# A change to a kernel

A Trainium2 kernel in raw Bass. Each change is traced through the code before it is run; then its result is given, and at the end why.

## The inputs

The reference program's inputs, by name, type and shape:

~~~text
dense_ctx: float32 [512, 16]
ids: int32 [512, 32]
tbl_0: float32 [1250, 32]
tbl_1: float32 [125000, 32]
tbl_2: float32 [125000, 32]
tbl_3: float32 [125000, 32]
tbl_4: float32 [12500, 32]
tbl_5: float32 [12500, 32]
tbl_6: float32 [1250, 32]
tbl_7: float32 [1250, 32]
tbl_8: float32 [125000, 32]
tbl_9: float32 [12500, 32]
tbl_10: float32 [12500, 32]
tbl_11: float32 [125000, 32]
tbl_12: float32 [12500, 32]
tbl_13: float32 [1000, 32]
tbl_14: float32 [125000, 32]
tbl_15: float32 [1000, 32]
tbl_16: float32 [12500, 32]
tbl_17: float32 [125000, 32]
tbl_18: float32 [1000, 32]
tbl_19: float32 [12500, 32]
tbl_20: float32 [1000, 32]
tbl_21: float32 [1000, 32]
tbl_22: float32 [1000, 32]
tbl_23: float32 [1000, 32]
tbl_24: float32 [1250, 32]
tbl_25: float32 [1000, 32]
tbl_26: float32 [1250, 32]
tbl_27: float32 [1000, 32]
tbl_28: float32 [1000, 32]
tbl_29: float32 [1000, 32]
tbl_30: float32 [1250, 32]
tbl_31: float32 [1250, 32]
W_top1: float32 [272, 512]
b_top1: float32 [512]
W_top2: float32 [512, 256]
b_top2: float32 [256]
W_top3: float32 [256, 1]
L0_rec_filter_0: float32 [1, 1024, 128]
L0_rec_filter_1: float32 [1, 4096, 128]
~~~

## The kernel

This version passes the check below.

~~~python
from contextlib import ExitStack
import numpy as np
import concourse.bass as bass
from concourse import mybir
F32 = mybir.dt.float32
F32R = mybir.dt.float32r
I32 = mybir.dt.int32
U32 = mybir.dt.uint32
ALU = mybir.AluOpType
ACT = mybir.ActivationFunctionType
AX = mybir.AxisListType
B, F, D, N, DENSE = 512, 32, 32, 128, 16
TOP1, TOP2 = 512, 256
STACK = 64 + DENSE + 1
TOP_LOADS = 6
P = 128
BT = P // D
GB = 16
DT = P // GB
TILES = B // BT
TG = 4
GROUPS = TILES // TG
COLS = TG * P
KP = 5
SH = P // F
BANK = 512
HB = BANK // N
NK = F // HB
RING = 6
SLOTS = 3
BUFS = 3
LASTK = KP - 1
WHOLE = 1
SPLIT = KP - WHOLE
WARM_UP = 10
FIRST_ROWS = SLOTS * TG
PICKS = {"first": 0, 0: 1, 1: 2, 2: 3, 3: 4, 4: 5}
PICK_ORDER = (4, 0, 1, 2, 3)
W1_LOADS = 4
ACT_BANKS = ((0, 1, 3, 5, 6),) * TG
DVE_BANKS = tuple(tuple(k for k in range(NK) if k not in a) for a in ACT_BANKS)
FOLD = 6
FOLD_LAST = (10, 10, 10, 8)
HALVES = 2
def signals(banks, g, u, k):
    if k < 0:
        g, u, k = (g, u - 1, k + NK) if u else (g.plus(-1), TG - 1, k + NK)
    return g.times(sum(map(len, banks)), sum(map(len, banks[:u])) + sum(x <= k for x in banks[u]))
class Group:
    def __init__(self, i, r):
        self.i, self.r = (i if 0 <= r < SLOTS else i + r // SLOTS), r % SLOTS
    def plus(self, n):
        return Group(self.i, self.r + n)
    def times(self, k, add=0):
        return self.i * (SLOTS * k) + (self.r * k + add)
    def uses(self, k):
        return self.i * k + k
def wait(engine, semaphore, value):
    if not isinstance(value, int) or value > 0:
        engine.wait_ge(semaphore, value)
def over_groups(engine, body):
    body(Group(0, 0), 0)
    body(Group(0, 1), 1)
    loops = (GROUPS - 2) // SLOTS - 1
    with engine.Fori(0, loops) as i:
        for r in range(2, 2 + SLOTS):
            body(Group(i, r), None)
    for g in range(2 + SLOTS * loops, GROUPS):
        body(Group(g // SLOTS, g % SLOTS), g)
LAST = Group((GROUPS - 1) // SLOTS, (GROUPS - 1) % SLOTS)
def tower(nc, ids, bounds, copy_of, ones_of_b, picks, table, dense_x, dense_w, w0a, w0b, w1, wt1, wt2, bt2, wt3, y):
    ctx = ExitStack()
    with ctx:
        def sb(name, shape, dt=F32):
            return ctx.enter_context(nc.sbuf_tensor(name, shape, dt))
        def sem(name):
            return ctx.enter_context(nc.semaphore(name))
        et = nc.dram_tensor("et_scratch", [2 * F, B * D], F32, kind="Internal").ap()
        ids_sb = sb("ids_sb", [P, TILES], I32)
        idf = sb("idf", [P, TILES])
        neg = sb("neg", [P, TILES])
        bounds_sb = sb("bounds_sb", [P, 3])
        rows = sb("rows", [P, TILES + TG], U32)
        rows_now = sb("rows_now", [P, SLOTS, TG], U32)
        gat = sb("gat", [P, SLOTS, TG * D])
        es = sb("es", [P, SLOTS, TG, F])
        first = sb("first", [P, COLS])
        second = sb("second", [P, KP, COLS])
        z = sb("z", [P, KP, COLS])
        z_hi = sb("z_hi", [P, KP, COLS], F32R)
        z_lo = sb("z_lo", [P, KP, COLS], F32R)
        copy_sb = sb("copy_sb", [P, 2])
        picks_sb = sb("picks_sb", [P, BT, 2, P + P // 2])
        c_both = sb("c_both", [P, SLOTS, 2 * COLS], F32R)
        w0_sum = sb("w0_sum", [P, KP, N])
        w0_hi = sb("w0_hi", [P, KP, N], F32R)
        w0_lo = sb("w0_lo", [P, KP, N], F32R)
        w1_hi = sb("w1_hi", [P, F, N], F32R)
        w1_lo = sb("w1_lo", [P, F, N], F32R)
        prod = sb("prod", [P, BUFS, F // 2, N, 2])
        csum = sb("csum", [P, SLOTS, N, TG])
        c1_parts = sb("c1_parts", [P, N, TG])
        c1 = sb("c1", [P, SLOTS, N])
        ones_b = sb("ones_b", [P, GB])
        h0 = sb("h0", [P, B])
        dense_x_sb = sb("dense_x_sb", [STACK, B])
        dense_w_sb = sb("dense_w_sb", [STACK, TOP1])
        dense_x_r = sb("dense_x_r", [STACK, B], F32R)
        dense_w_r = sb("dense_w_r", [STACK, TOP1], F32R)
        h0_hi = sb("h0_hi", [P, B], F32R)
        h0_lo = sb("h0_lo", [P, B], F32R)
        h1 = sb("h1", [P, B])
        c1_end = sb("c1_end", [P, TG, N])
        wt1_sb = sb("wt1_sb", [P, 2, TOP1])
        wt1_hi = sb("wt1_hi", [P, 2, TOP1], F32R)
        wt1_lo = sb("wt1_lo", [P, 2, TOP1], F32R)
        wt2_hi = sb("wt2_hi", [P, TOP1 // P, TOP2], F32R)
        wt2_lo = sb("wt2_lo", [P, TOP1 // P, TOP2], F32R)
        wt2_sb = sb("wt2_sb", [P, TOP1 // P, TOP2])
        bt2_sb = sb("bt2_sb", [P, TOP2 // P])
        wt3_sb = sb("wt3_sb", [P, TOP2 // P])
        y_sb = sb("y_sb", [1, B])
        w1_raw, w0_raw = (prod[:, b, :, :, :].rearrange("p a n t -> p (a n t)").rearrange("p (h n) -> p h n", n=N)
                          for b in (2, 1))
        c_hi, c_lo = c_both[:, :, 0:COLS], c_both[:, :, COLS:2 * COLS]
        w0a_sb = w0_raw[:, 0:KP, :]
        w0b_sb = w0_raw[:, KP:2 * KP, :]
        a1_hi, a1_lo = (x[:, 0:TOP1 // P * HB, :].rearrange("p (k h) n -> p k (h n)", h=HB) for x in (w1_hi, w1_lo))
        a2 = second[:, 0:2, :]
        h1_hi, h1_lo = z_hi[:, 3, :], z_lo[:, 3, :]
        ps_y = ctx.enter_context(nc.psum_tensor("ps_y", [P, RING, BANK], F32))
        ps_c = ctx.enter_context(nc.psum_tensor("ps_c", [P, COLS], F32))
        ps_h1 = ctx.enter_context(nc.psum_tensor("ps_h1", [P, B], F32))
        ids_in = sem("ids_in")
        w0_in = sem("w0_in")
        w1_in = [sem(f"w1_in{n}") for n in range(W1_LOADS)]
        top_in = sem("top_in")
        rows_step = sem("rows_step")
        rows_past = sem("rows_past")
        w_ready = sem("w_ready")
        w1_hi_ready = sem("w1_hi_ready")
        w1_lo_ready = sem("w1_lo_ready")
        picks_zeroed = sem("picks_zeroed")
        picks_in = sem("picks_in")
        picked = sem("picked")
        first_copied = sem("first_copied")
        w0_step = sem("w0_step")
        ones_in = sem("ones_in")
        rows_staged = sem("rows_staged")
        pool_passed = sem("pool_passed")
        sp_passed = sem("sp_passed")
        gathered = [sem(f"gathered{s}") for s in range(SLOTS)]
        et_written = sem("et_written")
        pairs_in = [sem(f"pairs_in{k}") for k in range(KP)]
        es_ready = sem("es_ready")
        z_ready = sem("z_ready")
        z_hi_ready = sem("z_hi_ready")
        z_lo_ready = sem("z_lo_ready")
        l0_done = sem("l0_done")
        c_hi_ready = sem("c_hi_ready")
        c_lo_ready = sem("c_lo_ready")
        first_c_hi = sem("first_c_hi")
        first_c_lo = sem("first_c_lo")
        h0_done = sem("h0_done")
        y_ready = sem("y_ready")
        act_scaled = sem("act_scaled")
        dve_scaled = sem("dve_scaled")
        folded = sem("folded")
        reduced = sem("reduced")
        parts_rectified = sem("parts_rectified")
        c1_ready = sem("c1_ready")
        h1_done = sem("h1_done")
        end_rectified = sem("end_rectified")
        h1_hi_ready = sem("h1_hi_ready")
        h1_ready = sem("h1_ready")
        stacked_rest = sem("stacked_rest")
        h1_lo_ready = sem("h1_lo_ready")
        last_h1_lo = sem("last_h1_lo")
        top_hi_ready = sem("top_hi_ready")
        top_lo_ready = sem("top_lo_ready")
        a1_hi_ready = sem("a1_hi_ready")
        a1_lo_ready = sem("a1_lo_ready")
        mm_top = sem("mm_top")
        act_top = sem("act_top")
        dve_top = sem("dve_top")
        y_out = sem("y_out")
        block = ctx.enter_context(nc.Block())
        def buffer_of(g, u):
            return (TG * g.r + u) % BUFS
        def before(g, u, n=1):
            return (g, u - n) if u >= n else (g.plus(-1), u + TG - n)
        def fields_folded(g, u):
            return FOLD_LAST[u] if isinstance(g.i, int) and g.times(1) == GROUPS - 1 else FOLD
        def bank_of(g, u, k):
            return (NK * (TG * g.r + u) + k) % RING
        free = [ps_y[:, bank_of(LAST, TG - 1, k), :] for k in range(NK - RING, NK)]
        ps_a1, ps_a2, ps_out = [ps_c[:, :]] + free[:3], free[3:5], free[5]
        early, late = slice(0, GB * (GROUPS - 1)), slice(GB * (GROUPS - 1), B)
        @block.sync
        def _(sp):
            sp.dma_start(ids_sb[:, :], ids).then_inc(ids_in, 16)
            sp.dma_start(bounds_sb[:, :], bounds).then_inc(ids_in, 16)
            def filters(n):
                fields = slice(n * F // W1_LOADS, (n + 1) * F // W1_LOADS)
                sp.dma_start(w1_raw[:, fields, :], w1[:, fields, :]).then_inc(w1_in[n], 16)
            filters(0)
            sp.dma_start(w0a_sb, w0a).then_inc(w0_in, 16)
            sp.dma_start(w0b_sb, w0b).then_inc(w0_in, 16)
            sp.dma_start(copy_sb[:, :], copy_of).then_inc(w0_in, 16)
            sp.wait_ge(picks_zeroed, 1)
            for q in range(BT):
                sp.dma_start(picks_sb[q * F:(q + 1) * F, q, :, :], picks).then_inc(picks_in, 16)
            sp.dma_start(ones_b[:, :], ones_of_b).then_inc(ones_in, 16)
            sp.wait_ge(gathered[0], 16 * TG)
            for n in range(1, W1_LOADS):
                filters(n)
            def stage(g):
                sp.dma_start(rows_now[:, g.r, :], rows[:, bass.ds(g.times(TG), TG)]).then_inc(rows_staged, 16)
            def pairs(g, following=False):
                cols = g.times(COLS)
                sp.wait_ge(gathered[g.r], g.uses(16 * TG))
                sp.sem_inc(sp_passed, 1)
                if following:
                    stage(g.plus(1))
                for copy in range(2):
                    here = et[copy * F:(copy + 1) * F, bass.ds(cols, COLS)].rearrange("f (b c) -> b f c", b=BT)
                    sp.dma_start(here, gat[:, g.r, :]).then_inc(et_written, 16)
                sp.wait_ge(et_written, g.times(32))
                sp.sem_inc(sp_passed, 1)
                wait(sp, z_ready, g.times(KP))
                sp.sem_inc(sp_passed, 1)
                row = B * D
                lead = et[0:1, bass.ds(cols, COLS)]
                def shifted(rows_on, step):
                    return bass.AP(tensor=lead.tensor, offset=lead.offset + rows_on * row,
                                   ap=[[row, F], [step, SH], [1, COLS]])
                sp.dma_start(first[:, :], shifted(0, 0)).then_inc(pairs_in[0], 16)
                for k in range(KP):
                    sp.dma_start(second[:, k, :], shifted(SH * k, row if k < LASTK else 0)).then_inc(pairs_in[k], 16)
            for g in range(1, SLOTS):
                pairs(Group(0, g))
            sp.wait_ge(rows_step, 10)
            sp.wait_ge(rows_past, 1)
            stage(Group(0, SLOTS))
            sp.dma_start(wt1_sb[:, :, :], wt1[0:2 * P, :].rearrange("(k p) n -> p k n", p=P)).then_inc(top_in, 16)
            sp.dma_start(dense_w_sb[:, :], dense_w).then_inc(top_in, 16)
            sp.dma_start(wt2_sb[:, :, :], wt2.rearrange("(k p) n -> p k n", p=P)).then_inc(top_in, 16)
            sp.dma_start(wt3_sb[:, :], wt3).then_inc(top_in, 16)
            sp.dma_start(bt2_sb[:, :], bt2).then_inc(top_in, 16)
            sp.dma_start(dense_x_sb[:, :], dense_x).then_inc(top_in, 16)
            def body(g, number):
                if number is None or number + SLOTS < GROUPS:
                    pairs(g.plus(SLOTS), number is None or number + SLOTS + 1 < GROUPS)
            over_groups(sp, body)
            sp.wait_ge(act_top, 2)
            sp.dma_start(y, y_sb[:, :]).then_inc(y_out, 16)
            sp.wait_ge(y_out, 16)
        @block.gpsimd
        def _(pool):
            def gather(g, tiles):
                if 0 in tiles:
                    pool.wait_ge(es_ready, g.times(1, 1 - SLOTS))
                    wait(pool, et_written, g.times(32, -32 * SLOTS))
                    pool.wait_ge(rows_staged, g.times(16, 16 * (1 - SLOTS)))
                    pool.sem_inc(pool_passed, 1)
                for u in tiles:
                    pool.indirect_dma_start(
                        out=gat[:, g.r, u * D:(u + 1) * D], out_offset=None, in_=table,
                        in_offset=bass.IndirectOffsetOnAxis(ap=rows_now[:, g.r, u:u + 1], axis=0),
                    ).then_inc(gathered[g.r], 16)
            def split_z(g, k):
                pool.wait_ge(z_hi_ready, g.times(SPLIT, k + 1 - WHOLE))
                wait(pool, l0_done, g.times(1))
                nc.gpsimd.tensor_tensor(z_lo[:, k, :], z[:, k, :], z_hi[:, k, :].bitcast(F32),
                                        ALU.subtract).then_inc(z_lo_ready, 1)
            def multiply(g, k):
                pool.wait_ge(pairs_in[k], g.times(32 if k == 0 else 16))
                if k < WHOLE:
                    wait(pool, l0_done, g.times(1))
                else:
                    wait(pool, z_lo_ready, g.times(SPLIT, k + 1 - KP))
                nc.gpsimd.tensor_tensor(z[:, k, :], first[:, :], second[:, k, :], ALU.mult).then_inc(z_ready, 1)
            def fold(g, u):
                count = fields_folded(g, u)
                last_bank = (2 * count - 1) // HB
                pool.wait_ge(act_scaled, signals(ACT_BANKS, g, u, last_bank))
                pool.wait_ge(dve_scaled, signals(DVE_BANKS, g, u, last_bank))
                buf = buffer_of(g, u)
                low, high = prod[:, buf, 0:count // 2, :, :], prod[:, buf, count // 2:count, :, :]
                nc.gpsimd.tensor_tensor(high, high, low, ALU.add).then_inc(folded, 1)
            def stack_rest(rounded, whole, at):
                nc.gpsimd.tensor_tensor(rounded[at, :], whole[at, :], rounded[at, :].bitcast(F32),
                                        ALU.subtract).then_inc(stacked_rest, 1)
            nc.gpsimd.memset(picks_sb[:, :, :, :], 0.0).then_inc(picks_zeroed, 1)
            pool.wait_ge(rows_step, 5)
            for n in range(FIRST_ROWS):
                pool.indirect_dma_start(
                    out=gat[:, n // TG, n % TG * D:(n % TG + 1) * D], out_offset=None, in_=table,
                    in_offset=bass.IndirectOffsetOnAxis(ap=rows[:, n:n + 1], axis=0),
                ).then_inc(gathered[n // TG], 16)
            Z_AT_FIRST = {0: ((1, 0), (1, 1), (1, 2)), 1: ((1, 3), (1, 4)), 3: ((2, 0),)}
            Z_LO_AT_FIRST = {1: (1,), 2: (2, 3, 4)}
            Z_AT = {0: ((1, 1), (1, 2), (1, 3)), 1: ((1, 4),), 3: ((2, 0),)}
            Z_LO_AT = {1: (1, 2), 2: (3, 4)}
            def body(g, number):
                more = number is None or number + 1 < GROUPS
                for u in range(TG):
                    products = (Z_AT_FIRST if number == 0 else Z_AT).get(u, ())
                    splits = (Z_LO_AT_FIRST if number == 0 else Z_LO_AT).get(u, ()) if more else ()
                    for n in range(max(len(products), len(splits))):
                        if n < len(products) and (number is None or number + products[n][0] < GROUPS):
                            multiply(g.plus(products[n][0]), products[n][1])
                        if n < len(splits):
                            split_z(g.plus(1), splits[n])
                    if u >= 2 and (number is None or number + SLOTS < GROUPS):
                        gather(g.plus(SLOTS), ((0,), (1, 2, 3))[u - 2])
                    fold(g, u)
                    if (number, u) == (GROUPS - 3, 2):
                        pool.wait_ge(top_in, TOP_LOADS * 16)
                        nc.gpsimd.tensor_copy(wt1_hi[:, :, :], wt1_sb[:, :, :]).then_inc(top_hi_ready, 1)
                    if (number, u) == (GROUPS - 3, 3):
                        pool.wait_ge(top_hi_ready, 1)
                        nc.gpsimd.tensor_tensor(wt1_lo[:, :, :], wt1_sb[:, :, :], wt1_hi[:, :, :].bitcast(F32),
                                                ALU.subtract).then_inc(top_lo_ready, 1)
                    if (number, u) == (GROUPS - 2, 1):
                        nc.gpsimd.tensor_copy(wt2_hi[:, :, :], wt2_sb[:, :, :]).then_inc(top_hi_ready, 1)
                    if (number, u) == (GROUPS - 2, 2):
                        pool.wait_ge(top_hi_ready, 2)
                        nc.gpsimd.tensor_tensor(wt2_lo[:, :, :], wt2_sb[:, :, :], wt2_hi[:, :, :].bitcast(F32),
                                                ALU.subtract).then_inc(top_lo_ready, 1)
                    if (number, u) == (GROUPS - 2, 3):
                        nc.gpsimd.tensor_copy(dense_x_r[:, :], dense_x_sb[:, :]).then_inc(top_hi_ready, 1)
                        nc.gpsimd.tensor_copy(dense_w_r[:, :], dense_w_sb[:, :]).then_inc(top_hi_ready, 1)
                    if (number, u) == (GROUPS - 1, 0):
                        pool.wait_ge(top_hi_ready, 4)
                        pool.wait_ge(folded, LAST.times(TG, 1))
                        stack_rest(dense_x_r, dense_x_sb, slice(32, 32 + DENSE))
                        pool.wait_ge(stacked_rest, 1)
                        stack_rest(dense_w_r, dense_w_sb, slice(64, STACK))
                        pool.wait_ge(stacked_rest, 2)
                    if (number, u) == (GROUPS - 1, 1):
                        pool.wait_ge(h0_done, GROUPS)
                        nc.gpsimd.tensor_copy(h0_hi[:, :], h0[:, :]).then_inc(top_hi_ready, 1)
                        pool.wait_ge(top_hi_ready, 5)
                        nc.gpsimd.tensor_tensor(h0_lo[:, :], h0[:, :], h0_hi[:, :].bitcast(F32),
                                                ALU.subtract).then_inc(top_lo_ready, 1)
            over_groups(pool, body)
            pool.wait_ge(h1_ready, 1)
            pool.wait_ge(h1_hi_ready, 1)
            nc.gpsimd.tensor_tensor(h1_lo[:, early], h1[:, early], h1_hi[:, early].bitcast(F32),
                                    ALU.subtract).then_inc(h1_lo_ready, 1)
        @block.scalar
        def _(act):
            def split_z(g, k):
                act.wait_ge(z_ready, g.times(KP, k + 1))
                wait(act, l0_done, g.times(1))
                nc.scalar.activation(z_hi[:, k, :], z[:, k, :], ACT.Copy,
                                     scale=copy_sb[:, 0:1] if k == LASTK else 1.0).then_inc(z_hi_ready, 1)
            def rectify_first(tiles, hi_ready):
                act.wait_ge(l0_done, 1)
                cols = slice(tiles.start * P, tiles.stop * P)
                nc.scalar.activation(c_hi[:, 0, cols], ps_c[:, cols], ACT.Relu).then_inc(hi_ready, 1)
            def rectify_hi(g):
                act.wait_ge(l0_done, g.times(1, 1))
                if not isinstance(g.i, int) or g.i > 0:
                    act.wait_ge(h0_done, g.times(1, 1 - SLOTS))
                nc.scalar.activation(c_hi[:, g.r, :], ps_c[:, :], ACT.Relu).then_inc(c_hi_ready, 1)
            def rectify_parts(g):
                act.wait_ge(reduced, g.times(TG * HALVES, TG * HALVES))
                wait(act, c1_ready, g.times(1))
                nc.scalar.activation(c1_parts[:, :, :], csum[:, g.r, :, :], ACT.Relu).then_inc(parts_rectified, 1)
            def rectify_end(u):
                act.wait_ge(reduced, LAST.times(TG * HALVES, (u + 1) * HALVES))
                nc.scalar.activation(c1_end[:, u, :], csum[:, LAST.r, :, u], ACT.Relu).then_inc(end_rectified, 1)
            def scale(g, u, k):
                if k == ACT_BANKS[u][0]:
                    if u == 0:
                        act.wait_ge(es_ready, g.times(1, 1))
                    wait(act, reduced, g.times(TG * HALVES, (u + 1 - BUFS) * HALVES))
                act.wait_ge(y_ready, g.times(TG * NK, u * NK + k + 1))
                for j in range(HB):
                    h = HB * k + j
                    last = nc.scalar.activation(prod[:, buffer_of(g, u), h // 2, :, h % 2],
                                                ps_y[:, bank_of(g, u, k), j * N:(j + 1) * N], ACT.Copy,
                                                scale=es[:, g.r, u, h:h + 1])
                last.then_inc(act_scaled, 1)
            def round_w1(banks):
                for k in banks:
                    act.wait_ge(w1_in[k * W1_LOADS // NK], 16)
                    nc.scalar.activation(w1_hi[:, k * HB:(k + 1) * HB, :], w1_raw[:, k * HB:(k + 1) * HB, :],
                                         ACT.Copy).then_inc(w1_hi_ready, 1)
            round_w1((0, 1))
            act.wait_ge(picked, 1)
            nc.scalar.activation(first[:, :], ps_y[:, PICKS["first"], :], ACT.Copy).then_inc(first_copied, 1)
            act.wait_ge(w0_in, 48)
            act.wait_ge(z_ready, 1)
            nc.scalar.activation(z_hi[:, LASTK, :], z[:, LASTK, :], ACT.Copy, scale=copy_sb[:, 0:1]).then_inc(z_hi_ready, SPLIT)
            round_w1((2, 3, 4, 5))
            rectify_first(slice(0, 1), first_c_hi)
            rectify_first(slice(1, TG), c_hi_ready)
            round_w1((6, 7))
            def body(g, number):
                more = number is None or number + 1 < GROUPS
                for u in range(TG):
                    for k in range(NK):
                        if number == 0 and (u, k) == (2, 0):
                            act.wait_ge(w1_lo_ready, NK)
                        if k in ACT_BANKS[u]:
                            scale(g, u, k)
                        for (n, chunk), at in (Z_HI_AT_FIRST if number == 0 else Z_HI_AT).items():
                            if at == (u, k) and (number is None or number + n < GROUPS):
                                split_z(g.plus(n), chunk)
                        if (u, k) == (1, 6) and number != 0:
                            rectify_parts(g.plus(-1))
                        if number == GROUPS - 1 and (u, k) in ((2, 7), (3, 5)):
                            rectify_end(u - 2)
                        if more and (u, k) == (3, 1):
                            rectify_hi(g.plus(1))
            Z_HI_AT_FIRST = {(1, 1): (0, 5), (1, 2): (0, 7), (1, 3): (1, 1), (1, 4): (1, 5)}
            Z_HI_AT = {(1, 1): (0, 3), (1, 2): (0, 5), (1, 3): (1, 0), (1, 4): (1, 5)}
            over_groups(act, body)
            act.wait_ge(h1_done, GROUPS - 1)
            nc.scalar.activation(h1_hi[:, early], ps_h1[:, early], ACT.Copy).then_inc(h1_hi_ready, 1)
            nc.scalar.activation(h1[:, early], ps_h1[:, early], ACT.Copy).then_inc(h1_ready, 1)
            rectify_end(2)
            rectify_end(3)
            act.wait_ge(h1_done, GROUPS)
            nc.scalar.activation(h1_hi[:, late], ps_h1[:, late], ACT.Copy).then_inc(h1_hi_ready, 1)
            for j in range(TOP1 // P):
                act.wait_ge(mm_top, j + 1)
                nc.scalar.activation(a1_hi[:, j, :], ps_a1[j], ACT.Relu).then_inc(a1_hi_ready, 1)
            act.wait_ge(mm_top, 5)
            nc.scalar.activation(a2[:, 0, :], ps_a2[0], ACT.Relu, bias=bt2_sb[:, 0:1]).then_inc(act_top, 1)
            act.wait_ge(mm_top, 7)
            nc.scalar.activation(y_sb[:, :], ps_out[0:1, :], ACT.Copy).then_inc(act_top, 1)
        @block.vector
        def _(dve):
            nc.vector.memset(rows[:, TILES:TILES + TG], 0).then_inc(rows_past, 1)
            dve.wait_ge(ids_in, 32)
            for part, at in ((slice(0, FIRST_ROWS), 0), (slice(FIRST_ROWS, TILES), 5)):
                nc.vector.tensor_copy(idf[:, part], ids_sb[:, part]).then_inc(rows_step, 1)
                dve.wait_ge(rows_step, at + 1)
                nc.vector.tensor_scalar(neg[:, part], idf[:, part], 0.0, bounds_sb[:, 1:2], ALU.is_lt,
                                        ALU.mult).then_inc(rows_step, 1)
                dve.wait_ge(rows_step, at + 2)
                nc.vector.tensor_tensor(idf[:, part], idf[:, part], neg[:, part], ALU.add).then_inc(rows_step, 1)
                dve.wait_ge(rows_step, at + 3)
                nc.vector.tensor_scalar(neg[:, part], idf[:, part], 0.0, bounds_sb[:, 0:1], ALU.max,
                                        ALU.min).then_inc(rows_step, 1)
                dve.wait_ge(rows_step, at + 4)
                nc.vector.tensor_scalar(rows[:, part], neg[:, part], bounds_sb[:, 2:3], None, ALU.add).then_inc(rows_step, 1)
            dve.wait_ge(w0_in, 48)
            nc.vector.tensor_tensor(w0_sum[:, :, :], w0a_sb, w0b_sb, ALU.add).then_inc(w0_step, 1)
            dve.wait_ge(w0_step, 1)
            nc.vector.tensor_copy(w0_hi[:, :, :], w0_sum[:, :, :]).then_inc(w0_step, 1)
            dve.wait_ge(w0_step, 2)
            nc.vector.tensor_tensor(w0_lo[:, 0:LASTK, :], w0_sum[:, 0:LASTK, :], w0_hi[:, 0:LASTK, :].bitcast(F32),
                                    ALU.subtract).then_inc(w_ready, 1)
            nc.vector.scalar_tensor_tensor(out=w0_lo[:, LASTK, :], in0=w0_hi[:, LASTK, :].bitcast(F32), scalar=copy_sb[:, 1:2],
                                           in1=w0_sum[:, LASTK, :], op0=ALU.mult, op1=ALU.add).then_inc(w_ready, 1)
            def turn(g):
                dve.wait_ge(gathered[g.r], g.uses(16 * TG))
                nc.vector.transpose(es[:, g.r, :, :], gat[:, g.r, :].rearrange("p (u o d) -> p o u d", u=TG, d=DT)).then_inc(es_ready, 1)
            def multiply_picked(k, place):
                dve.wait_ge(picked, place)
                nc.vector.tensor_tensor(z[:, k, :], first[:, :], ps_y[:, PICKS[k], :], ALU.mult).then_inc(z_ready, 1)
            def rest_first(tiles, lo_ready):
                dve.wait_ge(first_c_hi, 1)
                dve.wait_ge(c_hi_ready, 1)
                cols = slice(tiles.start * P, tiles.stop * P)
                nc.vector.scalar_tensor_tensor(out=c_lo[:, 0, cols], in0=ps_c[:, cols], scalar=0.0,
                                               in1=c_hi[:, 0, cols].bitcast(F32),
                                               op0=ALU.max, op1=ALU.subtract).then_inc(lo_ready, 1)
            def rest_c(g):
                dve.wait_ge(c_hi_ready, g.times(1, 1))
                nc.vector.scalar_tensor_tensor(out=c_lo[:, g.r, :], in0=ps_c[:, :], scalar=0.0, in1=c_hi[:, g.r, :].bitcast(F32),
                                               op0=ALU.max, op1=ALU.subtract).then_inc(c_lo_ready, 1)
            def sum_h0(g):
                dve.wait_ge(c_lo_ready, g.times(1, 1))
                nc.vector.tensor_reduce(
                    h0[:, bass.ds(g.times(GB), GB)],
                    c_both[:, g.r, :].bitcast(F32).rearrange("p (o b d) -> p b o d", b=GB, d=DT),
                    AX.XY, ALU.add).then_inc(h0_done, 1)
            def scale(g, u, k):
                if k == DVE_BANKS[u][0]:
                    if u == 0:
                        dve.wait_ge(es_ready, g.times(1, 1))
                    wait(dve, reduced, g.times(TG * HALVES, (u + 1 - BUFS) * HALVES))
                dve.wait_ge(y_ready, g.times(TG * NK, u * NK + k + 1))
                fields = slice(HB * k, HB * (k + 1))
                pairs = slice(HB // 2 * k, HB // 2 * (k + 1))
                nc.vector.tensor_tensor(
                    prod[:, buffer_of(g, u), pairs, :, :],
                    ps_y[:, bank_of(g, u, k), :].rearrange("p (a n t) -> p a n t", n=N, t=2),
                    es[:, g.r, u, fields].rearrange("p (a t) -> p a t", t=2).unsqueeze(2).to_broadcast([P, HB // 2, N, 2]),
                    ALU.mult).then_inc(dve_scaled, 1)
            def reduce(g, u, half):
                if half == 0:
                    dve.wait_ge(folded, g.times(TG, u + 1))
                    dve.wait_ge(act_scaled, signals(ACT_BANKS, g, u, NK - 1))
                    dve.wait_ge(dve_scaled, signals(DVE_BANKS, g, u, NK - 1))
                maps = slice(half * N // HALVES, (half + 1) * N // HALVES)
                nc.vector.tensor_reduce(csum[:, g.r, maps, u], prod[:, buffer_of(g, u), fields_folded(g, u) // 2:F // 2, maps, :].rearrange("p a n t -> p n a t"),
                                        AX.XY, ALU.add).then_inc(reduced, 1)
            def add_parts(g):
                dve.wait_ge(parts_rectified, g.times(1, 1))
                nc.vector.tensor_reduce(c1[:, g.r, :], c1_parts[:, :, :], AX.X, ALU.add).then_inc(c1_ready, 1)
            def rest_w1(k):
                dve.wait_ge(w1_hi_ready, k + 1)
                part = slice(k * HB, (k + 1) * HB)
                nc.vector.tensor_tensor(w1_lo[:, part, :], w1_raw[:, part, :],
                                        w1_hi[:, part, :].bitcast(F32), ALU.subtract).then_inc(w1_lo_ready, 1)
            rest_w1(0)
            rest_w1(1)
            dve.wait_ge(first_copied, 1)
            for place, k in enumerate(PICK_ORDER):
                multiply_picked(k, place + 2)
                if place in (2, 3):
                    rest_w1(place)
            dve.wait_ge(z_hi_ready, SPLIT)
            nc.vector.tensor_tensor(z_lo[:, LASTK, :], z[:, LASTK, :], z_hi[:, LASTK, :].bitcast(F32),
                                    ALU.subtract).then_inc(z_lo_ready, SPLIT)
            turn(Group(0, 0))
            rest_w1(4)
            rest_w1(5)
            rest_first(slice(0, 1), first_c_lo)
            rest_first(slice(1, TG), c_lo_ready)
            def body(g, number):
                more = number is None or number + 1 < GROUPS
                for u in range(TG):
                    for k in range(NK):
                        if number == 0 and u == 0 and k in (0, 3):
                            rest_w1({0: 6, 3: 7}[k])
                        if k in DVE_BANKS[u]:
                            scale(g, u, k)
                        if number == 0 and (u, k) == (1, 2):
                            sum_h0(g)
                        closing = number == GROUPS - 1 and u == 3
                        if k == 2 and closing:
                            reduce(g, 2, 0)
                        elif k == 2 and not (number == 0 and u < 2):
                            reduce(*before(g, u, 2), 1)
                        if (u, k) == (2, 4) and number != 0:
                            add_parts(g.plus(-1))
                        if k == 6 and closing:
                            reduce(g, 2, 1)
                        elif k == 6 and not (number == 0 and u == 0):
                            reduce(*before(g, u), 0)
                        if number == GROUPS - 1 and (u, k) == (2, 7):
                            reduce(g, 1, 1)
                        if number != 0 and (u, k) == (0, 4):
                            sum_h0(g)
                        if more and (u, k) == (2, 3):
                            turn(g.plus(1))
                        if more and (u, k) == (3, 3):
                            rest_c(g.plus(1))
            over_groups(dve, body)
            for half in range(HALVES):
                reduce(LAST, TG - 1, half)
            dve.wait_ge(h1_hi_ready, 2)
            nc.vector.tensor_tensor(h1_lo[:, late], ps_h1[:, late], h1_hi[:, late].bitcast(F32),
                                    ALU.subtract).then_inc(last_h1_lo, 1)
            for j in range(TOP1 // P):
                dve.wait_ge(a1_hi_ready, j + 1)
                nc.vector.scalar_tensor_tensor(out=a1_lo[:, j, :], in0=ps_a1[j], scalar=0.0, in1=a1_hi[:, j, :].bitcast(F32),
                                               op0=ALU.max, op1=ALU.subtract).then_inc(a1_lo_ready, 1)
            dve.wait_ge(mm_top, 6)
            nc.vector.tensor_scalar(a2[:, 1, :], ps_a2[1], bt2_sb[:, 1:2], 0.0, ALU.add, ALU.max).then_inc(dve_top, 1)
        @block.tensor
        def _(pe):
            def layer0(g, k, number=None):
                if k == 0:
                    wait(pe, c_lo_ready, g.times(1))
                if k < WHOLE or (number == 0 and k < LASTK):
                    if number == 0:
                        pe.wait_ge(z_ready, PICK_ORDER.index(k) + 1)
                    else:
                        pe.wait_ge(z_ready, g.times(KP, k + 1))
                    nc.tensor.matmul(ps_c[:, :], w0_sum[:, k, :], z[:, k, :].rearrange("p (b o d) -> p o b d", b=GB, d=DT),
                                     start=(k == 0), stop=False)
                    return
                pe.wait_ge(z_lo_ready, g.times(SPLIT, k + 1 - WHOLE))
                high, low = (x[:, k, :].rearrange("p (b o d) -> p o b d", b=GB, d=DT) for x in (z_hi, z_lo))
                if k == LASTK:
                    nc.tensor.matmul(ps_c[:, :], w0_lo[:, k, :], low, start=False, stop=True).then_inc(l0_done, 1)
                    return
                nc.tensor.matmul(ps_c[:, :], w0_hi[:, k, :], high, start=(k == 0), stop=False)
                nc.tensor.matmul(ps_c[:, :], w0_lo[:, k, :], high, start=False, stop=False)
                nc.tensor.matmul(ps_c[:, :], w0_hi[:, k, :], low, start=False, stop=False)
            def layer1(g, u, k, number, parts=("hi", "lo")):
                if number is None or number > 0 or NK * u + k >= RING:
                    wait(pe, act_scaled, signals(ACT_BANKS, g, u, k - RING))
                    wait(pe, dve_scaled, signals(DVE_BANKS, g, u, k - RING))
                if number == 0 and u == 0:
                    pe.wait_ge(w1_lo_ready, k + 1)
                out = ps_y[:, bank_of(g, u, k), :]
                hi, lo = (x[:, g.r, u * P:(u + 1) * P] for x in (c_hi, c_lo))
                w_hi, w_lo = (x[:, k * HB:(k + 1) * HB, :].rearrange("p h n -> p (h n)") for x in (w1_hi, w1_lo))
                if "hi" in parts:
                    nc.tensor.matmul(out, hi, w_hi, start=True, stop=False)
                    nc.tensor.matmul(out, hi, w_lo, start=False, stop=False)
                if "lo" not in parts:
                    return
                if number == 0 and u == 0 and k == 0:
                    pe.wait_ge(first_c_lo, 1)
                elif k == 0 and u == (1 if number == 0 else 0):
                    pe.wait_ge(c_lo_ready, g.times(1, 1))
                nc.tensor.matmul(out, lo, w_hi, start=False, stop=True).then_inc(y_ready, 1)
            def sum_h1(g):
                pe.wait_ge(c1_ready, g.times(1, 1))
                nc.tensor.matmul(ps_h1[:, bass.ds(g.times(GB), GB)], c1[:, g.r, :], ones_b[:, :],
                                 start=True, stop=True).then_inc(h1_done, 1)
            pe.wait_ge(ones_in, 16)
            pe.wait_ge(w_ready, 2)
            for n in range(WARM_UP):
                nc.tensor.matmul(ps_y[:, 0, :], w0_hi[:, 0, :], w0_hi[:, 0:BANK // N, :].rearrange("p k n -> p (k n)"),
                                 start=True, stop=True)
            pe.wait_ge(picks_in, 16 * BT)
            pe.wait_ge(gathered[0], 16 * TG)
            for load in ("first",) + PICK_ORDER:
                table_of, shift = {"first": (1, 0), LASTK: (1, P // 2)}.get(load) or (0, 16 * load)
                for q in range(BT):
                    last = nc.tensor.matmul(ps_y[:, PICKS[load], q * P:(q + 1) * P], picks_sb[:, q, table_of, shift:shift + P],
                                            gat[:, 0, :], start=True, stop=True)
                last.then_inc(picked, 1)
            for k in range(KP):
                layer0(Group(0, 0), k, 0)
            Z_USED_AT_FIRST = ((1, 1), (1, 6), (2, 2), (2, 5), (2, 7))
            Z_USED_AT = ((0, 6), (1, 6), (2, 1), (2, 4), (2, 6))
            def body(g, number):
                more = number is None or number + 1 < GROUPS
                z_used_at = Z_USED_AT_FIRST if number == 0 else Z_USED_AT
                for u in range(TG):
                    if number == 0 and u == 0:
                        pe.wait_ge(first_c_hi, 1)
                    elif u == (1 if number == 0 else 0):
                        pe.wait_ge(c_hi_ready, g.times(1, 1))
                    for k in range(NK):
                        if number == GROUPS - 1 and u == 3 and k in (6, 7):
                            top_start(k - 5)
                        if number == 0 and u == 0 and k < 2:
                            layer1(g, u, k, number, ("hi",))
                            if k == 1:
                                layer1(g, u, 0, number, ("lo",))
                                layer1(g, u, 1, number, ("lo",))
                        else:
                            layer1(g, u, k, number)
                        if more and (u, k) in z_used_at:
                            layer0(g.plus(1), z_used_at.index((u, k)))
                        if (u, k) == (3, 3) and number != 0:
                            sum_h1(g.plus(-1))
                        if number == GROUPS - 1 and (u, k) == (3, 1):
                            pe.wait_ge(c_lo_ready, GROUPS)
                            pe.wait_ge(top_lo_ready, 3)
                            pe.wait_ge(stacked_rest, 2)
                            top_start(0)
            def top_start(j):
                if j > 0:
                    pe.wait_ge(act_scaled, signals(ACT_BANKS, LAST, TG - 1, NK - RING + j - 1))
                    pe.wait_ge(dve_scaled, signals(DVE_BANKS, LAST, TG - 1, NK - RING + j - 1))
                cols = slice(j * P, (j + 1) * P)
                nc.tensor.matmul(ps_a1[j], dense_w_r[:, cols], dense_x_r[:, :], start=True, stop=False)
                nc.tensor.matmul(ps_a1[j], wt1_hi[:, 0, cols], h0_hi[:, :], start=False, stop=False)
                nc.tensor.matmul(ps_a1[j], wt1_lo[:, 0, cols], h0_hi[:, :], start=False, stop=False)
                nc.tensor.matmul(ps_a1[j], wt1_hi[:, 0, cols], h0_lo[:, :], start=False, stop=False)
            def add_h1(j, columns, weights, values, stop):
                return nc.tensor.matmul(ps_a1[j][:, columns], weights[:, 1, j * P:(j + 1) * P], values[:, columns],
                                        start=False, stop=stop)
            def sum_end(u):
                pe.wait_ge(end_rectified, u + 1)
                return nc.tensor.matmul(ps_h1[:, late], c1_end[:, u, :], ones_b[:, :], start=(u == 0), stop=(u == TG - 1))
            over_groups(pe, body)
            top_start(3)
            pe.wait_ge(h1_hi_ready, 1)
            for j in range(TOP1 // P):
                add_h1(j, early, wt1_hi, h1_hi, False)
                add_h1(j, early, wt1_lo, h1_hi, False)
            pe.wait_ge(h1_lo_ready, 1)
            for j in range(TOP1 // P):
                add_h1(j, early, wt1_hi, h1_lo, False)
            sum_end(0)
            sum_end(1)
            sum_end(2)
            sum_end(3).then_inc(h1_done, 1)
            pe.wait_ge(h1_hi_ready, 2)
            for j in range(TOP1 // P):
                add_h1(j, late, wt1_hi, h1_hi, False)
                add_h1(j, late, wt1_lo, h1_hi, False)
            pe.wait_ge(last_h1_lo, 1)
            for j in range(TOP1 // P):
                add_h1(j, late, wt1_hi, h1_lo, True).then_inc(mm_top, 1)
            pe.wait_ge(act_scaled, signals(ACT_BANKS, LAST, TG - 1, NK - 1))
            pe.wait_ge(dve_scaled, signals(DVE_BANKS, LAST, TG - 1, NK - 1))
            for k in range(TOP1 // P):
                pe.wait_ge(a1_hi_ready, k + 1)
                for j in range(TOP2 // P):
                    cols = slice(j * P, (j + 1) * P)
                    nc.tensor.matmul(ps_a2[j], wt2_hi[:, k, cols], a1_hi[:, k, :], start=(k == 0), stop=False)
                    nc.tensor.matmul(ps_a2[j], wt2_lo[:, k, cols], a1_hi[:, k, :], start=False, stop=False)
                pe.wait_ge(a1_lo_ready, k + 1)
                for j in range(TOP2 // P):
                    last = nc.tensor.matmul(ps_a2[j], wt2_hi[:, k, j * P:(j + 1) * P], a1_lo[:, k, :],
                                            start=False, stop=(k == TOP1 // P - 1))
                    if k == TOP1 // P - 1:
                        last.then_inc(mm_top, 1)
            for k in range(TOP2 // P):
                pe.wait_ge(*((act_top, 1), (dve_top, 1))[k])
                last = nc.tensor.matmul(ps_out[0:1, :], wt3_sb[:, k:k + 1], a2[:, k, :],
                                        start=(k == 0), stop=(k == TOP2 // P - 1))
            last.then_inc(mm_top, 1)
def filters_by_bank(w1):
    w = w1.reshape(NK, HB, N, N).transpose(2, 0, 1, 3)
    out = np.empty((N, NK, HB * N), w1.dtype)
    for k in range(NK):
        bank = w[:, k]
        if k in DVE_BANKS[0]:
            bank = bank.reshape(N, HB // 2, 2, N).transpose(0, 1, 3, 2)
        out[:, k] = bank.reshape(N, HB * N)
    return out.reshape(N, F, N)
def row_picks():
    step, same = (np.zeros((F, P + P // 2), np.float32) for _ in range(2))
    for p in range(P + P // 2):
        step[(p // SH + p % SH) % F, p] = 1
        same[p // SH % F, p] = 1
    return np.stack([step, same], 1)
def pair_rows():
    a = np.full((F, SH, KP), F * F)
    b = np.full((F, SH, KP), F * F)
    for k in range(KP):
        for s in range(SH):
            dist = SH * k + (s if k < LASTK else 0)
            if k == LASTK and s == SH - 1:
                continue
            for h in range(F):
                m = (h + dist) % F
                if dist < F // 2 or (dist == F // 2 and h < F // 2):
                    a[h, s, k] = F * h + m
                    if dist:
                        b[h, s, k] = F * m + h
    return a.reshape(P, KP), b.reshape(P, KP)
def stacked(rows, last):
    out = np.zeros((STACK, rows.shape[1]), np.float32)
    for at in (0, 32, 64):
        out[at:at + DENSE] = rows
    for at in (0, 64):
        out[at + DENSE] = last
    return out
def kernel(**inputs):
    import concourse.bacc as bacc
    from concourse.bass_utils import run_bass_kernel_spmd
    x = {name: np.asarray(a) for name, a in inputs.items()}
    tables = [x[f"tbl_{f}"] for f in range(F)]
    counts = np.array([t.shape[0] for t in tables])
    bases = np.cumsum(counts) - counts
    rows_a, rows_b = pair_rows()
    w0 = np.concatenate([x["L0_rec_filter_0"][0], np.zeros((1, N), np.float32)])
    arrays = {
        "ids": np.ascontiguousarray(x["ids"].reshape(GROUPS, BT, TG, F).transpose(1, 3, 0, 2).reshape(P, TILES)),
        "bounds": np.tile(np.stack([counts - 1, counts, bases], 1).astype(np.float32), (BT, 1)),
        "copy_of": np.tile(np.array([[0, 0], [1, 0], [0, -1], [0, 0]], np.float32), (F, 1)),
        "ones_of_b": np.kron(np.eye(GB, dtype=np.float32), np.ones((DT, 1), np.float32)),
        "picks": row_picks(),
        "table": np.concatenate(tables),
        "dense_x": stacked(x["dense_ctx"].T, np.ones((1, B), np.float32)),
        "dense_w": stacked(x["W_top1"][2 * P:], x["b_top1"][None, :]),
        "w0a": w0[rows_a],
        "w0b": w0[rows_b],
        "w1": filters_by_bank(x["L0_rec_filter_1"][0]),
        "wt1": x["W_top1"],
        "wt2": x["W_top2"],
        "bt2": np.ascontiguousarray(x["b_top2"].reshape(TOP2 // P, P).T),
        "wt3": np.ascontiguousarray(x["W_top3"].reshape(TOP2 // P, P).T),
    }
    nc = bacc.Bacc("TRN2", target_bir_lowering=False, num_devices=1)
    args = [nc.dram_tensor(n, a.shape, mybir.dt.from_np(a.dtype), kind="ExternalInput").ap() for n, a in arrays.items()]
    y = nc.dram_tensor("y", (1, B), F32, kind="ExternalOutput").ap()
    tower(nc, *args, y)
    r = run_bass_kernel_spmd(nc, [arrays], core_ids=[0])
    return r.results[0]["y"].reshape(B, 1)
~~~

## The check

Each version is built for the chip and then run in the instruction-level simulator with its race detector on. The run must end, and the outputs must be finite and agree with the reference within bounds. A version can fail by a data race, a semaphore race, a deadlock, NaN or inf, wrong values, a read of memory that it has not written, or a refusal by the build. The simulator fills memory that was never written with NaN and refuses most reads of bytes that still belong to an earlier tile.

## Change 1, to the kernel above

~~~diff
--- before.py
+++ after.py
@@ -75,6 +75,7 @@
             return ctx.enter_context(nc.sbuf_tensor(name, shape, dt))
         def sem(name):
             return ctx.enter_context(nc.semaphore(name))
+        h1_rows = nc.dram_tensor("h1_scratch", [N, B], F32, kind="Internal").ap()
         et = nc.dram_tensor("et_scratch", [2 * F, B * D], F32, kind="Internal").ap()
         ids_sb = sb("ids_sb", [P, TILES], I32)
         idf = sb("idf", [P, TILES])
@@ -101,6 +102,8 @@
         csum = sb("csum", [P, SLOTS, N, TG])
         c1_parts = sb("c1_parts", [P, N, TG])
         c1 = sb("c1", [P, SLOTS, N])
+        c1_turned = sb("c1_turned", [P, N])
+        h1_sums = sb("h1_sums", [P, SLOTS, GB])
         ones_b = sb("ones_b", [P, GB])
         h0 = sb("h0", [P, B])
         dense_x_sb = sb("dense_x_sb", [STACK, B])
@@ -172,7 +175,11 @@
         h1_done = sem("h1_done")
         end_rectified = sem("end_rectified")
         h1_hi_ready = sem("h1_hi_ready")
-        h1_ready = sem("h1_ready")
+        c1_turned_ready = sem("c1_turned_ready")
+        h1_summed = sem("h1_summed")
+        h1_written = sem("h1_written")
+        h1_in = sem("h1_in")
+        early_h1_hi = sem("early_h1_hi")
         stacked_rest = sem("stacked_rest")
         h1_lo_ready = sem("h1_lo_ready")
         last_h1_lo = sem("last_h1_lo")
@@ -195,9 +202,10 @@
             return (NK * (TG * g.r + u) + k) % RING
         free = [ps_y[:, bank_of(LAST, TG - 1, k), :] for k in range(NK - RING, NK)]
         ps_a1, ps_a2, ps_out = [ps_c[:, :]] + free[:3], free[3:5], free[5]
-        early, late = slice(0, GB * (GROUPS - 1)), slice(GB * (GROUPS - 1), B)
+        early, late, last_rows = slice(0, GB * (GROUPS - 2)), slice(GB * (GROUPS - 2), B), slice(GB * (GROUPS - 1), B)
         @block.sync
         def _(sp):
+            sp.sem_inc(h1_written, 16 * BT * SLOTS)
             sp.dma_start(ids_sb[:, :], ids).then_inc(ids_in, 16)
             sp.dma_start(bounds_sb[:, :], bounds).then_inc(ids_in, 16)
             def filters(n):
@@ -248,10 +256,21 @@
             sp.dma_start(wt3_sb[:, :], wt3).then_inc(top_in, 16)
             sp.dma_start(bt2_sb[:, :], bt2).then_inc(top_in, 16)
             sp.dma_start(dense_x_sb[:, :], dense_x).then_inc(top_in, 16)
+            def write_h1(g):
+                sp.wait_ge(h1_summed, g.times(1, 1))
+                sp.sem_inc(sp_passed, 1)
+                for j in range(BT):
+                    lead = h1_rows[D * j:D * j + 1, bass.ds(g.times(GB), GB)]
+                    there = bass.AP(tensor=lead.tensor, offset=lead.offset, ap=[[BT, BT], [B, D], [1, BT]])
+                    sp.dma_start(there, h1_sums[:, g.r, BT * j:BT * (j + 1)]).then_inc(h1_written, 16)
             def body(g, number):
+                if number is None or number > 1:
+                    write_h1(g.plus(-2))
                 if number is None or number + SLOTS < GROUPS:
                     pairs(g.plus(SLOTS), number is None or number + SLOTS + 1 < GROUPS)
             over_groups(sp, body)
+            sp.wait_ge(h1_written, 16 * BT * (GROUPS - 2 + SLOTS))
+            sp.dma_start(h1[:, early], h1_rows[:, early]).then_inc(h1_in, 16)
             sp.wait_ge(act_top, 2)
             sp.dma_start(y, y_sb[:, :]).then_inc(y_out, 16)
             sp.wait_ge(y_out, 16)
@@ -338,6 +357,13 @@
                         pool.wait_ge(stacked_rest, 1)
                         stack_rest(dense_w_r, dense_w_sb, slice(64, STACK))
                         pool.wait_ge(stacked_rest, 2)
+                    if (number, u) == (GROUPS - 1, 2):
+                        pool.wait_ge(h1_in, 16)
+                        pool.wait_ge(l0_done, GROUPS)
+                        nc.gpsimd.tensor_copy(h1_hi[:, early], h1[:, early]).then_inc(early_h1_hi, 1)
+                        pool.wait_ge(early_h1_hi, 1)
+                        nc.gpsimd.tensor_tensor(h1_lo[:, early], h1[:, early], h1_hi[:, early].bitcast(F32),
+                                                ALU.subtract).then_inc(h1_lo_ready, 1)
                     if (number, u) == (GROUPS - 1, 1):
                         pool.wait_ge(h0_done, GROUPS)
                         nc.gpsimd.tensor_copy(h0_hi[:, :], h0[:, :]).then_inc(top_hi_ready, 1)
@@ -345,10 +371,6 @@
                         nc.gpsimd.tensor_tensor(h0_lo[:, :], h0[:, :], h0_hi[:, :].bitcast(F32),
                                                 ALU.subtract).then_inc(top_lo_ready, 1)
             over_groups(pool, body)
-            pool.wait_ge(h1_ready, 1)
-            pool.wait_ge(h1_hi_ready, 1)
-            nc.gpsimd.tensor_tensor(h1_lo[:, early], h1[:, early], h1_hi[:, early].bitcast(F32),
-                                    ALU.subtract).then_inc(h1_lo_ready, 1)
         @block.scalar
         def _(act):
             def split_z(g, k):
@@ -419,12 +441,9 @@
             Z_HI_AT_FIRST = {(1, 1): (0, 5), (1, 2): (0, 7), (1, 3): (1, 1), (1, 4): (1, 5)}
             Z_HI_AT = {(1, 1): (0, 3), (1, 2): (0, 5), (1, 3): (1, 0), (1, 4): (1, 5)}
             over_groups(act, body)
-            act.wait_ge(h1_done, GROUPS - 1)
-            nc.scalar.activation(h1_hi[:, early], ps_h1[:, early], ACT.Copy).then_inc(h1_hi_ready, 1)
-            nc.scalar.activation(h1[:, early], ps_h1[:, early], ACT.Copy).then_inc(h1_ready, 1)
             rectify_end(2)
             rectify_end(3)
-            act.wait_ge(h1_done, GROUPS)
+            act.wait_ge(h1_done, 2)
             nc.scalar.activation(h1_hi[:, late], ps_h1[:, late], ACT.Copy).then_inc(h1_hi_ready, 1)
             for j in range(TOP1 // P):
                 act.wait_ge(mm_top, j + 1)
@@ -505,6 +524,14 @@
             def add_parts(g):
                 dve.wait_ge(parts_rectified, g.times(1, 1))
                 nc.vector.tensor_reduce(c1[:, g.r, :], c1_parts[:, :, :], AX.X, ALU.add).then_inc(c1_ready, 1)
+            def turn_c1(g):
+                dve.wait_ge(c1_ready, g.times(1, 1))
+                nc.vector.transpose(c1_turned[:, :], c1[:, g.r, :]).then_inc(c1_turned_ready, 1)
+            def sum_c1(g):
+                dve.wait_ge(c1_turned_ready, g.times(1, 1))
+                dve.wait_ge(h1_written, g.times(16 * BT, 16 * BT))
+                nc.vector.tensor_reduce(h1_sums[:, g.r, :], c1_turned[:, :].rearrange("p (j b d) -> p (j b) d", j=BT, d=DT),
+                                        AX.X, ALU.add).then_inc(h1_summed, 1)
             def rest_w1(k):
                 dve.wait_ge(w1_hi_ready, k + 1)
                 part = slice(k * HB, (k + 1) * HB)
@@ -550,6 +577,11 @@
                             reduce(g, 1, 1)
                         if number != 0 and (u, k) == (0, 4):
                             sum_h0(g)
+                        if number is None or 0 < number < GROUPS - 1:
+                            if (u, k) == (2, 7):
+                                turn_c1(g.plus(-1))
+                            if (u, k) == (3, 4):
+                                sum_c1(g.plus(-1))
                         if more and (u, k) == (2, 3):
                             turn(g.plus(1))
                         if more and (u, k) == (3, 3):
@@ -557,7 +589,7 @@
             over_groups(dve, body)
             for half in range(HALVES):
                 reduce(LAST, TG - 1, half)
-            dve.wait_ge(h1_hi_ready, 2)
+            dve.wait_ge(h1_hi_ready, 1)
             nc.vector.tensor_tensor(h1_lo[:, late], ps_h1[:, late], h1_hi[:, late].bitcast(F32),
                                     ALU.subtract).then_inc(last_h1_lo, 1)
             for j in range(TOP1 // P):
@@ -647,7 +679,7 @@
                             layer1(g, u, k, number)
                         if more and (u, k) in z_used_at:
                             layer0(g.plus(1), z_used_at.index((u, k)))
-                        if (u, k) == (3, 3) and number != 0:
+                        if (u, k) == (3, 3) and number == GROUPS - 1:
                             sum_h1(g.plus(-1))
                         if number == GROUPS - 1 and (u, k) == (3, 1):
                             pe.wait_ge(c_lo_ready, GROUPS)
@@ -668,10 +700,10 @@
                                         start=False, stop=stop)
             def sum_end(u):
                 pe.wait_ge(end_rectified, u + 1)
-                return nc.tensor.matmul(ps_h1[:, late], c1_end[:, u, :], ones_b[:, :], start=(u == 0), stop=(u == TG - 1))
+                return nc.tensor.matmul(ps_h1[:, last_rows], c1_end[:, u, :], ones_b[:, :], start=(u == 0), stop=(u == TG - 1))
             over_groups(pe, body)
             top_start(3)
-            pe.wait_ge(h1_hi_ready, 1)
+            pe.wait_ge(early_h1_hi, 1)
             for j in range(TOP1 // P):
                 add_h1(j, early, wt1_hi, h1_hi, False)
                 add_h1(j, early, wt1_lo, h1_hi, False)
@@ -682,7 +714,7 @@
             sum_end(1)
             sum_end(2)
             sum_end(3).then_inc(h1_done, 1)
-            pe.wait_ge(h1_hi_ready, 2)
+            pe.wait_ge(h1_hi_ready, 1)
             for j in range(TOP1 // P):
                 add_h1(j, late, wt1_hi, h1_hi, False)
                 add_h1(j, late, wt1_lo, h1_hi, False)
~~~

### Trace

1. The diff, in its order.
- New DRAM `h1_scratch` [128, 512]; new SBUF `c1_turned` [128, 128] and `h1_sums` [128, 3, 16].
- Semaphores: `h1_ready` goes; `c1_turned_ready`, `h1_summed`, `h1_written`, `h1_in`, `early_h1_hi` come.
- `early` becomes columns 0:480, `late` 480:512, `last_rows` 496:512.
- SP: `sem_inc(h1_written, 192)` at the start, `write_h1` per group, then a load into `h1`.
- Pool: the split of early `h1` moves to (31, 2); its tail goes.
- ACT: two early copies go, and `h1_done` is awaited at 2.
- DVE: `turn_c1`, `sum_c1`; `h1_hi_ready` is awaited at 1.
- PE: `sum_h1` only for number 31; `early_h1_hi` wait; `last_rows` in `sum_end`.

2. Space. Large tensors in bytes per partition: `prod` 49152, w1 pair 32768, `second` with the three z 40960, picks 6144, `c_both` 12288, w0 7680, `gat`/`es`/`first` 5120, `csum`/`c1_parts`/`c1` 9728, `h0` with its split 6144, dense 8192, `h1` and `c1_end` 4096, wt1 and wt2 24576, `y_sb` 2048. These total 208896. Small ones (ids, `idf`, `neg`, `rows`, and so on) add 2212, giving 211108. New tensors add 512 + 192, giving 211812, against about 212,800 for about 208 KiB. It fits by about 1,000 bytes, before small alignment padding.

3. Index arithmetic of the new sum. `c1` partition is b*8+d. VectorE transposes 32×32 blocks, so `c1_turned[32a+i, 32j+8b'+d]` = `c1[32a+8b'+d, 32j+i]`. The reduce over d yields `h1_sums[32a+i, 4j+b']`, the sum for n = 32j+i and b = 4a+b'. The destination starts at row 32j, column 16g, with `[[4, 4], [512, 32], [1, 4]]`: row 32j+i, column 16g+4a+b'. The values land correctly, and the source walks [128, 4] with partitions in dim 0.

4. Which groups are covered? DVE runs the new pair for numbers 1 to 30, hence groups 0 to 29. SP writes for numbers 2 to 31, again groups 0 to 29. The tail bodies are Group(9,2), (10,0), (10,1); `plus(-2)` gives 27, 28, 29. Columns 0:480 are all written before the load. Final wait: 64*33 = 2112 = 192 + 30*64, so it demands every increment.

5. Deadlock? SP number 2 waits `h1_summed` ≥ 1, set in DVE body 1 at (3, 4). That body needs gathers and pairs for groups 1 and 2, issued earlier on SP. Pool at (31, 2) waits `h1_in`, which needs DVE body 30 only. No cycle.

6. `c1_turned`: `sum_c1` waits `c1_turned_ready`, and `turn_c1` waits `c1_ready`. Could `turn_c1(g+1)` overwrite it during `sum_c1(g)`? Between them DVE waits `dve_scaled` in `reduce`, counts raised by later DVE instructions of its FIFO queue. That orders the reuse.

7. End section. Early `h1_hi` is `z_hi[:, 3, 0:480]`; Pool waits `l0_done` 32 first, so the PE reads have ended. `h1_lo` early follows `early_h1_hi`; PE waits `early_h1_hi` and then `h1_lo_ready`. `sum_h1(30)` fills 480:496 and gives `h1_done` 1, `sum_end` fills 496:512 and gives 2; ACT waits 2. A second start in the bank clears bits only, and group 30's columns get no further addition. `h1_hi_ready` now has one increment and waits of 1.

8. Reuse of `h1_sums`. `sum_c1` has `dve.wait_ge(h1_written, g.times(16 * BT, 16 * BT))`, that is 64*(g+1). With the 192 credit:
- g = 0: 64, met by the credit.
- g = 2: 192, met by the credit.
- g = 3: 256, meant to be 192 plus group 0's four DMAs of 16, since slot 0 is overwritten.
- g = 29: 1920 = 192 + 64*27, meant to be groups 0 to 26.

9. Question: can 256 be reached without all of group 0's DMAs? `write_h1(1)` waits only `h1_summed` ≥ 2, and `write_h1(2)` only ≥ 3. Neither waits for `h1_written`; the sole SP wait on it comes after `over_groups`. `sum_c1(3)` follows `sum_c1(1)` and `sum_c1(2)` on DVE, so their writes may already be issued by then. Up to twelve DMAs thus raise one semaphore while the wait asks for four of them.

10. Does another SP wait between the writes drain them? `pairs` waits `gathered`, `et_written` and `z_ready`; none is raised by an `h1_written` DMA. The Trainium skill's DMA page says completion is not FIFO per issuing engine, and that two in-flight DMAs sharing a semaphore can let a wait pass before the earlier one has landed. So 256 can be met by three of group 0's plus one of group 1's.

11. Comparison with other shared DMA counts: `et_written` is awaited by SP after each pair for the full total, `gathered` is one per slot, `pairs_in` one per k, and `w1_in` one per load. There a next increment cannot be in flight at an intermediate wait. `h1_written` lacks that. The wait is meant to keep `sum_c1(3)` from writing `h1_sums[:, 0, :]` while group 0's DMA reads it. The credit itself precedes all DMAs on SP and causes no ambiguity.

12. Forecast. Indices, coverage, space and the end section close. The fault is the intermediate wait on `h1_written`, which increments of different groups can meet, from group 3 onward. The semaphore race should be reported first, though real spacing of one group between the writes makes actual wrong data unlikely.

Verdict before the run: it fails with a semaphore race (chance of passing: 24 in 100).

### Result

The version failed with a semaphore race.

~~~text
SemaphoreRace: DVE (I-2773) waits for semaphore $152 h1_written >= 256, which can be met by SP (I-151) (incremented it to 208), SP (I-156) (incremented it to 224), SP (I-161) (incremented it to 240), SP (I-166) (incremented it to 256) and also by SP (I-315) (incremented it to 336), SP (I-320) (incremented it to 352), SP (I-325) (incremented it to 368), SP (I-330) (incremented it to 384): on hardware the wait may pass after either.
~~~

## Trying a fix

Steps 9 and 10 found it: DVE's wait for `h1_written` >= 256 wants group 0's four increments (208 to 256), yet group 2's (336 to 384) may also meet it. One semaphore per `h1_sums` slot, each with its own credit of 64, separates them.

~~~diff
--- before.py
+++ after.py
@@ -178,5 +178,5 @@
         c1_turned_ready = sem("c1_turned_ready")
         h1_summed = sem("h1_summed")
-        h1_written = sem("h1_written")
+        h1_written = [sem(f"h1_written{s}") for s in range(SLOTS)]
         h1_in = sem("h1_in")
         early_h1_hi = sem("early_h1_hi")
@@ -206,5 +206,6 @@
         @block.sync
         def _(sp):
-            sp.sem_inc(h1_written, 16 * BT * SLOTS)
+            for s in range(SLOTS):
+                sp.sem_inc(h1_written[s], 16 * BT)
             sp.dma_start(ids_sb[:, :], ids).then_inc(ids_in, 16)
             sp.dma_start(bounds_sb[:, :], bounds).then_inc(ids_in, 16)
@@ -263,5 +264,5 @@
                     lead = h1_rows[D * j:D * j + 1, bass.ds(g.times(GB), GB)]
                     there = bass.AP(tensor=lead.tensor, offset=lead.offset, ap=[[BT, BT], [B, D], [1, BT]])
-                    sp.dma_start(there, h1_sums[:, g.r, BT * j:BT * (j + 1)]).then_inc(h1_written, 16)
+                    sp.dma_start(there, h1_sums[:, g.r, BT * j:BT * (j + 1)]).then_inc(h1_written[g.r], 16)
             def body(g, number):
                 if number is None or number > 1:
@@ -270,5 +271,6 @@
                     pairs(g.plus(SLOTS), number is None or number + SLOTS + 1 < GROUPS)
             over_groups(sp, body)
-            sp.wait_ge(h1_written, 16 * BT * (GROUPS - 2 + SLOTS))
+            for s in range(SLOTS):
+                sp.wait_ge(h1_written[s], 16 * BT * ((GROUPS - 2) // SLOTS + 1))
             sp.dma_start(h1[:, early], h1_rows[:, early]).then_inc(h1_in, 16)
             sp.wait_ge(act_top, 2)
@@ -530,5 +532,5 @@
             def sum_c1(g):
                 dve.wait_ge(c1_turned_ready, g.times(1, 1))
-                dve.wait_ge(h1_written, g.times(16 * BT, 16 * BT))
+                dve.wait_ge(h1_written[g.r], g.uses(16 * BT))
                 nc.vector.tensor_reduce(h1_sums[:, g.r, :], c1_turned[:, :].rearrange("p (j b d) -> p (j b) d", j=BT, d=DT),
                                         AX.X, ALU.add).then_inc(h1_summed, 1)
~~~

In slot 0 group 3 now waits for 128: the credit of 64 and group 0's four DMAs. Group 3's own DMAs follow that wait through `h1_summed`, so no uncounted increment can meet it. Each slot serves ten groups, so the final waits ask for 704, the full total. Two more semaphores are needed. The remaining risk is a second fault in the new end section that this race hid; the traced orders there hold, so passing is likely. Chance of passing: 85 in 100.

The patched version passed the check.

The pass confirms that neither the semaphore race nor a second fault shows in the simulator; the patched version was not run on a chip. The patch cures the fault: each slot's count now names the DMAs that must land before reuse. It keeps the whole change, the overlap between slots included, and costs two semaphores. The new final waits were tested only together with the other hunks.

## Why change 1 failed

The rule is the message's, and the Trainium skill's DMA page backs it for hardware: two in-flight DMAs sharing a semaphore can satisfy a wait early, so an increment that a wait does not count has to be ordered after that wait or after the increments it counts. Before the change the early sums went through `sum_h1` into `ps_h1`, with no DMA and no `h1_sums` slot to reuse. The wait is meant to keep `sum_c1(3)` from overwriting `h1_sums` slot 0 while group 0's DMA may still read it.

The trace in hindsight. The forecast was right. Steps 8 to 10 decided it. Recounting the sums confirms 211812 bytes, a spare of about 1,000, 2112 and 1920.

Step 5 is too narrow: `h1_in` "needs DVE body 30 only". The load also waits behind every SP body, including `pairs` for group 31 in number 28, which waits `z_ready` at 155; Pool's products for group 30 come before (31, 2), so no cycle follows. Step 5 also places the gathers for groups 1 and 2 on SP: Pool issues them, in its `FIRST_ROWS` loop, and only the `pairs` are SP's; the conclusion stands. Step 10 named "one of group 1's"; the arithmetic holds, though the message lists other increments, by their values likely group 2's.

The patched version, which keeps the other hunks, settles the doubts on indices, space and deadlock in the simulator. Step 11's "cannot be in flight" is too strong: when Pool waits for `et_written` in `gather`, a later group's writes can be in flight. That wait is safe because SP issues them only after its own wait for the earlier total, so they are ordered after the increments that Pool's wait counts. Step 12's "unlikely" wrong data is a guess.

To carry over. When several groups of DMAs add to one semaphore and a wait asks for an intermediate total, check that every increment it does not count is ordered after the wait or after the increments it counts; one semaphore per slot gives that order where the slot's next DMAs are issued only after the wait.
